# A change to a kernel

A Trainium2 kernel in raw Bass. Each change is traced through the code before it is run; then its result is given, and at the end why.

## The inputs

The reference program's inputs, by name, type and shape:

~~~text
L0_attn_x: float32 [4, 512, 128]
L0_attn_w_qkv: float32 [128, 384]
L0_attn_w_proj: float32 [128, 128]
L0_ffn_Wg: float32 [8, 128, 128]
L0_ffn_Wu: float32 [8, 128, 128]
L0_ffn_Wd: float32 [8, 128, 128]
L0_ffn_Wr: float32 [128, 8]
L0_ffn_temperature: float32 [1]
L1_attn_Wq: float32 [128, 128]
L1_attn_bq: float32 [128]
L1_attn_Wk: float32 [128, 128]
L1_attn_bk: float32 [128]
L1_attn_Wv: float32 [128, 128]
L1_attn_bv: float32 [128]
L1_attn_Wo: float32 [128, 128]
L1_attn_bo: float32 [128]
L1_ffn_router_w: float32 [32, 128]
L1_ffn_router_bias: float32 [32]
L1_ffn_gate_w: float32 [32, 128, 128]
L1_ffn_up_w: float32 [32, 128, 128]
L1_ffn_down_w: float32 [32, 128, 128]
L1_ffn_sgate_w: float32 [512, 128]
L1_ffn_sup_w: float32 [512, 128]
L1_ffn_sdown_w: float32 [128, 512]
~~~

## The kernel

This version passes the check below. Parts that the changes do not touch are left out, as marked.

~~~python
import math
from contextlib import ExitStack
import numpy as np
import concourse.bass as bass
from concourse import mybir
F32 = mybir.dt.float32
F32R = mybir.dt.float32r
U32 = mybir.dt.uint32
I32 = mybir.dt.int32
ALU = mybir.AluOpType
ACT = mybir.ActivationFunctionType
AX = mybir.AxisListType.X
P = 128
class Signal:
    def __init__(self, sem, step=1):
        self.sem, self.step, self.base = sem, step, 0
        self.inc = sem, step
    def __call__(self, n):
        return self.sem, self.base + n * self.step
    def ends(self, n):
        self.base += n * self.step
def build(nc, a, out):
    B, S, D = a["x"].shape
    T = B * S
    NT = T // P
    TB = S // P
    GW = 4 * P
    NG = T // GW
    PE, DVE, SCL, POOL, SP = nc.tensor, nc.vector, nc.scalar, nc.gpsimd, nc.sync
    with ExitStack() as ctx:
        def sb(name, shape, dt=F32, scope=ctx):
            return scope.enter_context(nc.sbuf_tensor(name, shape, dt))
        def signal(name, step=1):
            return Signal(ctx.enter_context(nc.semaphore(name)), step)
        banks = ctx.enter_context(nc.psum_tensor("banks", [P, 8, 512], F32))
        bank = [banks[:, n, :] for n in range(8)]
# ... lines 37 to 47 left out
        ones, before = sb("ones", [P, P]), sb("before", [P, P])
# ... lines 49 to 135 left out
        def DV(instruction):
            instruction.then_inc(*dve_chain.inc)
            links["dve"] += 1
            DVE.wait_ge(*dve_chain(links["dve"]))
        def PO(instruction):
            instruction.then_inc(*pool_chain.inc)
            links["pool"] += 1
            POOL.wait_ge(*pool_chain(links["pool"]))
        def keep_busy(n, b):
            for _ in range(n):
                PE.matmul(b[:, 0:3 * D], ident[:, :], wqkv[:, :], start=True, stop=True)
        def keep_warm(n, b):
            for _ in range(n):
                PE.matmul(b[:, 0:P], ident[:, :], ident[:, :], start=True, stop=True)
# ... lines 150 to 157 stand in the diff
                for t in ts:
                    last = DVE.bn_stats(out=stats[:, t, :], in_=x[:, t, :])
                DV(last)
                for t in ts:
# ... lines 162 to 164 left out
            def power(self, g):
                r = rstd[:, 4 * g:4 * g + 4]
                POOL.wait_ge(*var_ready(self.order[g] + 1))
                POOL.tensor_tensor(r, r, mhalf[:, 4 * g:4 * g + 4], ALU.pow).then_inc(*rstd_ready.inc)
            def normalise(self, g):
                DVE.wait_ge(*rstd_ready(self.order[g] + 1))
                if self.first:
                    DVE.wait_ge(*norms[self.first // NG - 1].transposed(g))
                for t in range(4 * g, 4 * g + 4):
# ... lines 174 to 181 stand in the diff
                    last = PE.transpose(bank[b][:, t * P:(t + 1) * P], xn[:, 4 * g + t, :], ident[:, :])
                last.then_inc(*xT_transposed.inc)
            def copy(self, g, b=6):
# ... lines 185 to 194 stand in the diff
                self.w = sb(f"w{name}", [P, 3, P], F32, scope)
                self.high, self.low = (sb(f"w_{n}{name}", [P, 2, P], F32R, scope) for n in ("high", "low"))
        kept = [Expert(f"{n}") for n in range(4)]
        sg = [sb(f"sg{p}", [P, GW]) for p in range(2)]
# ... lines 199 to 203 left out
        scaled_done, wtab_ready, sorted_low_ready = signal("scaled_done"), signal("wtab_ready"), signal("sorted_low_ready")
        gate_done, up_done, down_done = signal("gate_done"), signal("up_done"), signal("down_done")
        silu_done, hidden_done, added = signal("silu_done"), signal("hidden_done"), signal("added")
# ... lines 207 to 210 left out
        top = sb("top", [P, NT, 8])
# ... lines 212 to 214 left out
        class FFN0:
            E = 8
            PARTS = ((0, 1), (1, 2), (2, NG))
            @staticmethod
            def logits(g, norm):
                PE.wait_ge(*norm.ready(g))
# ... lines 221 to 236 left out
            def route(n):
# ... lines 238 to 240 left out
                total, none = (red[k][:, ids] for k in "ab")
# ... lines 242 to 282 left out
        NE, TOPK, SHARED = 32, 4, 4
        ROWS = P // 2
        PAIRS_OF_TILES = (T * TOPK // ROWS + NE) // 2
        QUADS = PAIRS_OF_TILES // 4
# ... lines 287 to 293 left out
        expert_rows = nc.dram_tensor("expert_rows", (TOPK * T + 4 * QUADS * P, D), F32, kind="Internal").ap()
# ... lines 295 to 300 left out
        class Routed:
            loaded = signal("routed_loaded", 16)
            w, scratch = sb("routed_w", [P, NE, 3 * P]), sb("routed_scratch", [P, 64 * P])
        routed = Routed()
        def parts_of(flat):
            taken = [0]
            def part(*shape):
                start = taken[0]
                taken[0] += math.prod(shape)
                piece = flat[:, start:taken[0]]
                return piece if len(shape) == 1 else piece.rearrange("p (a b) -> p a b", b=shape[1])
            return part
        mask_ready, rank_mm, rows_ready, dispatched = signal("mask_ready"), signal("rank_mm"), signal("rows_ready"), signal("dispatched", 16)
# ... lines 314 to 317 left out
        pair_mm, silu_ready, hr_ready, hrT_mm, hrT_ready = (signal(n) for n in ("pair_mm", "silu_ready", "hr_ready", "hrT_mm", "hrT_ready"))
        rows_mm, rows_out_ready = signal("rows_mm"), signal("rows_out_ready")
# ... lines 320 to 325 stand in the diff
        act_register = [SCL.alloc_register(f"act_expert{n}") for n in range(8)]
        act_row_register = [SCL.alloc_register(f"act_row{n}") for n in range(4)]
        sp_register = [SP.alloc_register(f"sp_row{n}") for n in range(16)]
        hot, product, mask = (r[n] for n in "bcd")
# ... lines 330 to 333 left out
        class Sorted:
            def __init__(self, name, scope, norm, splits, steps, ins, outs, following, output=None):
# ... lines 336 to 348 left out
                self.power, self.whole = own_sb("power", [P, 4, TOPK]), own_sb("whole", [P, 4, TOPK])
# ... lines 350 to 352 left out
            SOON = dict(variance=0, normalised=1, transposes=2, copy=3, logits=3, split=4, scores=4, top=4, hot=5, counted=5,
                        exp=5, rank=5, weights=6, rows=6, low=7)
            FIRST_TABLE = (1, 2, 3)
            SPREAD = dict(SOON, top=5, hot=6, counted=6, rank=6, weights=7, rows=7, low=9)
            def scalar_split(self, g):
                cols = slice(g * GW, (g + 1) * GW)
                SCL.wait_ge(*up_done(self.first // NG * (g + 1)))
                SCL.wait_ge(*self.norm.ready(g))
                SCL.copy(x_high[:, cols], xnT[:, cols]).then_inc(*x_high_ready.inc)
# ... lines 362 to 374 stand in the diff
                ts, ids = range(4 * g, 4 * g + 4), slice(4 * g, 4 * g + 4)
                self.norm.statistics(g, updated[g])
                yield "variance"
                self.norm.normalise(g)
                yield "normalised"
                power, whole = self.power[:, :, :], self.whole[:, :, :]
                logits = bank[7][:, 0:P].rearrange("p (t e) -> p t e", e=NE)
# ... lines 382 to 385 left out
                DVE.tensor_tensor(power, top[:, ids, 0:TOPK], top[:, ids, 0:1].broadcast_to([P, 4, TOPK]), ALU.subtract).then_inc(*route_exp_in.inc)
# ... lines 387 to 398 left out
                DVE.tensor_tensor(mask[:, ids, :], product4[:, :, 0, :], product4[:, :, 1, :], ALU.add).then_inc(*mask_ready.inc)
                DVE.wait_ge(*mask_ready(g + 1))
# ... lines 401 to 407 left out
                total = red["a"][:, ids]
# ... lines 409 to 418 left out
                rank = bank[7][:, P:2 * P].rearrange("p (t e) -> p t e", e=NE)
# ... lines 420 to 425 left out
            def vector_low(self, g):
                cols = slice(g * GW, (g + 1) * GW)
                DVE.wait_ge(*x_high_ready(self.splits + g + 1))
                DVE.tensor_tensor(x_low[:, cols], xnT[:, cols], x_high[:, cols], ALU.subtract).then_inc(*sorted_low_ready.inc)
# ... lines 430 to 440 left out
            def tensor_rank(self, g):
                PE.wait_ge(*mask_ready(g + 1))
                rank = bank[7][:, P:2 * P]
# ... lines 444 to 585 left out
            def vector_shared_add(self, g):
                xg = x[:, 4 * g:4 * g + 4, :]
# ... lines 588 to 603 left out
            def tensor_down(self, s, experts):
                g, e = divmod(s - self.first, SHARED)
                PE.wait_ge(*hidden_done(s + 1))
                if e == 0 and g > 1:
                    PE.wait_ge(*shared_added(g - 1))
# ... lines 609 to 616 left out
            def tiles(self, room):
# ... lines 618 to 626 left out
                back = [home.rearrange("p (t n d) -> p t n d", n=TOPK, d=D)
# ... lines 628 to 640 left out
                def quad(signal_of_quad, q):
                    return signal_of_quad(q + 1)
# ... lines 643 to 648 stand in the diff
                                     expert_rows[g * TOPK * GW:(g + 1) * TOPK * GW, :].rearrange("(t p n) d -> p t (n d)", p=P, n=TOPK)
                                     ).then_inc(*back_loaded[g].inc)
# ... lines 651 to 653 left out
                    SP.wait_ge(*table_ready(1))
                    load_rows(0)
                    SP.wait_ge(*room)
                    SP.wait_ge(*dispatched(4 * TOPK * (NG - 2)))
                    for q in range(QUADS):
                        if q == HALF_QUADS:
                            SP.wait_ge(*third_dispatched(4 * TOPK))
                        if q == FIRST_QUADS:
                            SP.wait_ge(*table_ready(2))
                            SP.wait_ge(*last_dispatched(4 * TOPK))
                        if q > 2:
                            SP.wait_ge(*quad(tT_mm, q - 3))
                            SP.wait_ge(*goal_ready(q - 2))
                        if q > 0 and q % 2 == 0:
                            load_rows(q)
                        for i in range(3 if q > 2 else 4):
                            for h in range(2):
                                row = SP.snap(sp_register[8 * h + 4 * (q % 2) + i], min_val=0, max_val=NE * T - ROWS)
                                SP.dma_start(tile[q % 3][ROWS * h:ROWS * h + ROWS, i, :], sorted_rows[bass.ds(row, ROWS), :]).then_inc(
# ... lines 673 to 675 left out
                    for p in range(6):
                        SP.wait_ge(*returned[p](4 * len(range(p, BACK_QUADS, 6))))
                    load_back(0)
                    load_back(1)
                    if self.output is not None:
                        for p in range(6):
                            SP.wait_ge(*returned[p](4 * len(range(p, THREE_QUADS, 6))))
                        load_back(2)
                        self.store(0)
                        self.store(1)
                    for p in range(6):
                        SP.wait_ge(*returned[p](4 * len(range(p, QUADS, 6))))
# ... lines 688 to 696 stand in the diff
                            self.following.power(0)
                        POOL.wait_ge(*goal_ready(q + 1))
# ... lines 699 to 702 left out
                def scalar_engine():
# ... lines 704 to 718 left out
                    def silu(q):
                        SCL.wait_ge(*quad(pair_mm, q))
                        if q == 0:
                            SCL.wait_ge(*hidden_done(self.now))
# ... lines 723 to 768 left out
                def vector_engine():
# ... lines 770 to 774 left out
                    def goals(q):
                        rows, js = tile[q % 3], slice(4 * q, 4 * q + 4)
# ... lines 777 to 831 left out
                    else:
                        self.vector_sum(0)
                        for s in late:
                            self.vector_shared(s)
                            g, e = divmod(s - self.first, SHARED)
                            if s == self.now:
                                self.vector_sum(1)
                            if g == 3 and e == 0:
# ... lines 840 to 847 stand in the diff
                    def transposes(q):
                        PE.wait_ge(*loaded(q))
                        for i in range(4):
                            last = PE.transpose(bank[q % 2][:, i * P:(i + 1) * P], tile[q % 3][:, i, 0:D], ident[:, :])
                        last.then_inc(*tT_mm.inc)
# ... lines 853 to 859 left out
                    def weights(q, i, h, cols):
# ... lines 861 to 863 left out
                    def gate_up_rows(q):
                        PE.wait_ge(*odd_ready(q + 1))
                        for i in range(4):
                            for h in range(2):
                                rows = slice(i * P + ROWS * h, i * P + ROWS * h + ROWS)
# ... lines 869 to 876 left out
                    def down_rows(q):
                        PE.wait_ge(*quad(hrT_ready, q))
                        for i in range(4):
                            for h in range(2):
                                rows = slice(i * P + ROWS * h, i * P + ROWS * h + ROWS)
# ... lines 882 to 887 left out
                    for n in range(QUADS):
# ... lines 889 to 891 left out
                        elif n:
                            PE.wait_ge(*shared_added(2))
# ... lines 894 to 917 left out
                sync_engine()
                pool_engine()
# ... lines 920 to 927 stand in the diff
                dispatched.ends(4 * TOPK * (NG - 2))
                third_dispatched.ends(4 * TOPK)
                last_dispatched.ends(4 * TOPK)
# ... lines 931 to 938 left out
                for s in back_loaded:
                    s.ends(1)
            def store(self, g):
                SP.wait_ge(*self.combined[g])
                SP.dma_start(self.output[:, 4 * g:4 * g + 4, :], x[:, 4 * g:4 * g + 4, :]).then_inc(*stored.inc)
# ... lines 944 to 979 stand in the diff
            for s in (gate_done, up_done, down_done, silu_done, hidden_done):
                s.ends(steps)
            for s in (w_high_ready, w_low_ready):
                s.ends(sum(loaded))
# ... lines 984 to 987 left out
        def load_experts(experts, source, n):
            for e, expert in enumerate(experts):
                SP.dma_start(expert.w[:, :, :], source[e:e + 1, :, :, :].rearrange("o p k n -> p (o k) n")).then_inc(*expert_loaded[n].inc)
        def high_part(expert, i):
            SCL.wait_ge(*expert_loaded[i // 4](4))
            SCL.copy(expert.high[:, :, :], expert.w[:, 0:2, :]).then_inc(*w_high_ready.inc)
        def low_part(expert, i, engine=POOL):
            engine.wait_ge(*w_high_ready(i + 1))
            engine.tensor_tensor(expert.low[:, :, :], expert.w[:, 0:2, :], expert.high[:, :, :], ALU.subtract).then_inc(*w_low_ready.inc)
        def ffn0(updated, outer, norm, srt=None, following=None):
# ... lines 998 to 1004 left out
            rows, STEPS = FFN0.E, NG * FFN0.E
# ... lines 1006 to 1024 left out
            def add(engine, s):
                g = s // rows
                xg = x[:, 4 * g:4 * g + 4, :]
# ... lines 1028 to 1031 left out
            def sync_engine():
# ... lines 1033 to 1039 left out
                if srt:
                    for c in range(8):
                        SP.dma_start(routed.w[:, 4 * c:4 * c + 4, :], a["ffn1_w"][4 + 4 * c:8 + 4 * c, :, :, :]
                                     .rearrange("e k c n -> k e (c n)")).then_inc(*routed.loaded.inc)
            def pool_engine():
                def low(g):
# ... lines 1046 to 1059 left out
                for s in range(POOL_ADDS):
# ... lines 1061 to 1067 left out
                    if srt and s == rows - 1:
                        srt.norm.power(0)
                    for g in range(NG - 1):
                        if following and s == rows * (g + 1) + 1:
# ... lines 1072 to 1079 stand in the diff
                norm.copy(0)
                SCL.wait_ge(*norm.ready(0))
                SCL.copy(x_high[:, 0:GW], xnT[:, 0:GW]).then_inc(*x_high_ready.inc)
# ... lines 1083 to 1090 left out
                def scale(s):
# ... lines 1092 to 1101 left out
                for s in range(now):
                    if s < STEPS:
                        SCL.wait_ge(*gate_done(s + 1))
                        if s > 1:
                            SCL.wait_ge(*hidden_done(s - 1))
# ... lines 1107 to 1127 left out
            def vector_engine():
                def split(g):
# ... lines 1130 to 1285 left out
        def attn0(updated, scope, norm):
# ... lines 1287 to 1517 left out
                def evict_k(b):
                    DVE.wait_ge(*k_mm(b + 1))
                    DVE.tensor_copy(kT[:, b * S:(b + 1) * S], bank[3 * (b % 2) + 1][:, :]).then_inc(*k_ready.inc)
# ... lines 1521 to 1651 left out
                def reciprocals(b):
                    DVE.wait_ge(*sv_mm(2 * b + 2))
                    DVE.reciprocal(R1[:, :], bank[2][:, 0:P]).then_inc(*total_ready.inc)
# ... lines 1655 to 1658 left out
                def residual(b):
                    xb = x[:, b * TB:(b + 1) * TB, :]
                    DVE.wait_ge(*pr_mm(b + 1))
                    DVE.tensor_tensor(xb, bank[2][:, :].rearrange("p (j d) -> p j d", d=D), xb, ALU.add).then_inc(*res_done.inc)
# ... lines 1663 to 1677 left out
            def tensor_engine():
# ... lines 1679 to 1743 left out
                def values3(q):
                    PE.wait_ge(*e3t_ready(4 * q + 2))
                    PE.wait_ge(*e3t_ready(4 * q + 3))
                    for j in range(TB):
                        for i in range(4 * q, 4 * q + 4):
                            b, k, rows = item(i)
# ... lines 1750 to 1778 left out
                def scores1(i):
# ... lines 1780 to 1788 left out
                    rows = slice(b * S + t * P, b * S + (t + 1) * P)
# ... lines 1790 to 1851 left out
                def output(b):
                    PE.wait_ge(*svT_ready(b + 1))
                    for j in range(TB):
                        last = PE.matmul(bank[2][:, j * P:(j + 1) * P], svT[b % 2][:, j * P:(j + 1) * P], wproj[:, :], start=True, stop=True)
                    last.then_inc(*pr_mm.inc)
# ... lines 1857 to 1865 left out
                for b in range(B + 1):
# ... lines 1867 to 1869 left out
                    def turned(n):
                        if TURNED[b][n]:
                            turn_maxima(*TURNED[b][n])
# ... lines 1873 to 1917 left out
        def attn1(earlier, outer, norm, srt):
# ... lines 1919 to 1921 left out
            NW = 2 * S // P - 1
            HALVES = [range(0, NW, 2), range(1, NW, 2)]
            WA = len(HALVES[0])
            SC = 1.0 / math.sqrt(8.0)
            Ew, EwT = ([own(f"{n}{h}", [P, len(HALVES[h]), P]) for h in range(2)] for n in ("Ew", "EwT"))
            mw, sw = own("mw", [P, B, NW]), own("sw", [P, B, NW])
            oT, qT, kT = zip(*([own(f"{n}{p}", [P, S]) for n in ("oT", "qT1", "kT1")] for p in range(2)))
            vw1 = own("vw1", [P, (NW + 1) * D])
# ... lines 1930 to 1952 stand in the diff
                    SCL.activation(qT[b % 2][:, :], bank[0][:, :], ACT.Identity, bias=bq1[:, 0:1], scale=SC).then_inc(*q_ready.inc)
                def evict_k(b):
                    SCL.wait_ge(*k_mm(b + 1))
                    SCL.activation(kT[b % 2][:, :], bank[1][:, :], ACT.Identity, bias=bk1[:, 0:1]).then_inc(*k_ready.inc)
                def evict_v(b, parts=(0, 1)):
                    for h, n in ((0, 4), (1, NW - 4)):
                        if h not in parts:
                            continue
                        SCL.wait_ge(*v_mm(2 * b + h + 1))
                        SCL.copy(vw[b % 2][:, 4 * h * D:(4 * h + n) * D], bank[2 + h][:, 0:n * P]).then_inc(*v_ready.inc)
                def exp(b, h):
                    SCL.wait_ge(*mw_ready(2 * b + h + 1))
                    if b > 0:
                        SCL.wait_ge(*ewT_mm(2 * b + h - 1))
                    for k in range(len(HALVES[h])):
                        w = WA * h + k
                        last = SCL.activation(Ew[h][:, k, :], bank[h][:, k * P:(k + 1) * P], ACT.Exp, bias=mw[:, b, w:w + 1],
                                              accum_out=sw[:, b, w:w + 1])
                    last.then_inc(*ew_ready.inc)
                def evict(b, h):
                    SCL.wait_ge(*ewT_mm(2 * b + h + 1))
                    if b > 0:
                        SCL.wait_ge(*ov_mm(2 * b + h - 1))
                    SCL.copy(EwT[h][:, :, :].rearrange("p w q -> p (w q)"), bank[2 + h][:, 0:len(HALVES[h]) * P]).then_inc(*ewT_ready.inc)
                def averages(b):
                    bo, o = bank[4 + b % 2], oT[b % 2]
                    SCL.wait_ge(*ov_mm(2 * b + 2))
                    if b > 1:
                        SCL.wait_ge(*res_done(b - 1))
                    SCL.activation(o[:, 0:64], bo[:, 0:64], ACT.Identity, bias=bv1[:, 0:1])
                    SCL.activation(o[:, 64:S - 64], bo[:, 64:S - 64], ACT.Identity, bias=bv1[:, 0:1], scale=0.5)
                    SCL.activation(o[:, S - 64:S], bo[:, S - 64:S], ACT.Identity, bias=bv1[:, 0:1]).then_inc(*oT_ready.inc)
                SCL.wait_ge(*bias_ready(1))
                SCL.activation(primed[:, :], off_center[:, :], ACT.Exp)
# ... lines 1987 to 2015 stand in the diff
                    srt.scalar_shared(s)
                    if s == LATE["copy"]:
                        srt.norm.copy(LAST)
# ... lines 2019 to 2022 left out
            def vector_engine():
                def maximum(b, h):
                    k = len(HALVES[h])
                    DVE.wait_ge(*sc_mm(2 * b + h + 1))
                    DVE.tensor_reduce(out=mw[:, b, WA * h:WA * h + k], in_=bank[h][:, 0:k * P].rearrange("p (w c) -> p w c", c=P),
                                      axis=AX, op=ALU.max, negate=True).then_inc(*mw_ready.inc)
                def scale(b, h):
                    k = len(HALVES[h])
                    total = sw[:, b, WA * h:WA * h + k]
                    DVE.wait_ge(*ew_ready(2 * b + h + 1))
                    DV(DVE.reciprocal(total, total))
                    DVE.tensor_tensor(Ew[h][:, :, :], Ew[h][:, :, :], total.unsqueeze(2).broadcast_to([P, k, P]), ALU.mult).then_inc(*ew_scaled.inc)
                def residual(b):
                    xs = x[:, b * TB:(b + 1) * TB, :]
                    DVE.wait_ge(*po_mm(b + 1))
                    DVE.tensor_tensor(xs, bank[6][:, :].rearrange("p (j d) -> p j d", d=D), xs, ALU.add).then_inc(*res_done.inc)
                pieces = [srt.vector_group(b, done) for b in range(B)]
                tables, srt.rest_of_vector = srt.vector_first_table(), srt.vector_rest_table()
                def routed_piece(b, piece):
                    assert next(pieces[b]) == piece
                def last_shared_add():
                    xg = x[:, 3 * TB:4 * TB, :]
# ... lines 2045 to 2092 stand in the diff
                    if g and e == 0:
                        srt.vector_shared_add(g - 1)
                    for piece in Sorted.VECTOR[1:]:
# ... lines 2096 to 2104 left out
            def tensor_engine():
# ... lines 2106 to 2108 left out
                def project_q(b):
                    PE.wait_ge(*norm.ready(b))
                    if b:
                        PE.wait_ge(*ew_ready(2 * b - 1))
                    PE.matmul(bank[0][:, :], wq1[:, :], columns(b), start=True, stop=True).then_inc(*q_mm.inc)
                def project_k(b):
                    if b:
                        PE.wait_ge(*ew_ready(2 * b))
                    PE.matmul(bank[1][:, :], wk1[:, :], columns(b), start=True, stop=True).then_inc(*k_mm.inc)
                def project_v(b, parts=(0, 1)):
# ... lines 2119 to 2127 left out
                def scores(b, h):
                    PE.wait_ge(*q_ready(b + 1))
                    PE.wait_ge(*k_ready(b + 1))
                    for k, w in enumerate(HALVES[h]):
                        win = slice(w * 64, w * 64 + P)
                        last = PE.matmul(bank[h][:, k * P:(k + 1) * P], qT[b % 2][:, win], kT[b % 2][:, win], start=True, stop=True)
# ... lines 2134 to 2140 stand in the diff
                def values(b, h):
                    bo = bank[4 + b % 2]
                    PE.wait_ge(*ewT_ready(2 * b + h + 1))
                    if b > 1:
                        PE.wait_ge(*oT_ready(b - 1))
                    for k, w in enumerate(HALVES[h]):
# ... lines 2147 to 2153 stand in the diff
                    PE.wait_ge(*bank6_free[b])
                    PE.matmul(bank[6][:, :], ones[:, :], bo1[:, :].unsqueeze(1).broadcast_to([P, TB, D]), start=True, stop=False,
# ... lines 2156 to 2161 left out
                def last_shared_down(e):
                    PE.wait_ge(*hidden_done(e + 1 - SHARED))
                    for j in range(4):
                        last = PE.matmul(bank[5][:, j * P:(j + 1) * P], hT[e % 2][:, j * P:(j + 1) * P], kept[e].w[:, 2, :],
                                         start=False, stop=e == j == SHARED - 1, skip_group_check=True)
                    last.then_inc(*down_done.inc)
                tables, srt.rest_of_tensor = srt.tensor_first_table(), srt.tensor_rest_table()
                PE.wait_ge(*silu_done(-1))
                project_q(0)
                PE.wait_ge(*silu_done(0))
# ... lines 2172 to 2214 stand in the diff
                        srt.tensor_gate_up(s + 1, kept)
                    if s == LATE["transposes"]:
                        srt.norm.transposes(LAST, 3)
# ... lines 2218 to 2244 left out
        with ExitStack() as scope:
            one = Sorted("0", scope, norms[3], NG, 32, 3, 9, norms[4])
            ffn0(updated, scope, norms[2], srt=one)
# ... lines 2248 to 2255 stand in the diff
    import concourse.bacc as _bacc
    from concourse import mybir as _mybir
# ... lines 2258 to 2260 left out
    rows = lambda w: w.reshape(4, P, w.shape[1])
# ... lines 2262 to 2283 left out
~~~

## The check

Each version is built for the chip and then run in the instruction-level simulator with its race detector on. The run must end, and the outputs must be finite and agree with the reference within bounds. A version can fail by a data race, a semaphore race, a deadlock, NaN or inf, wrong values, a read of memory that it has not written, or a refusal by the build. The simulator fills memory that was never written with NaN and refuses most reads of bytes that still belong to an earlier tile.

## Change 1, to the kernel above

~~~diff
--- before.py
+++ after.py
@@ -150,8 +150,9 @@
         var_ready, rstd_ready, xn_ready = signal("var_ready"), signal("rstd_ready"), signal("xn_ready")
         xT_transposed, xT_ready = signal("xT_transposed"), signal("xT_ready")
         class Norm:
-            def __init__(self, first, order=None):
+            def __init__(self, first, order=None, turn=None):
                 self.first, self.order = first, order or range(first, first + NG)
+                self.turn = turn or self.order
             def statistics(self, g, ready):
                 ts = range(4 * g, 4 * g + 4)
                 DVE.wait_ge(*ready)
@@ -174,8 +175,8 @@
                     last = DVE.tensor_scalar(xn[:, t, :], x[:, t, :], mv[:, t, 0:1], rstd[:, t:t + 1], ALU.subtract, ALU.mult)
                 last.then_inc(*xn_ready.inc)
             def transposes(self, g, meanwhile=0, b=6):
-                if self.order[g]:
-                    PE.wait_ge(*xT_ready(self.order[g]))
+                if self.turn[g]:
+                    PE.wait_ge(*xT_ready(self.turn[g]))
                 keep_busy(meanwhile, bank[6])
                 PE.wait_ge(*xn_ready(self.order[g] + 1))
                 for t in range(4):
@@ -185,10 +186,10 @@
                 SCL.wait_ge(*self.transposed(g))
                 SCL.copy(xnT[:, g * GW:(g + 1) * GW], bank[b][:, :]).then_inc(*xT_ready.inc)
             def transposed(self, g):
-                return xT_transposed(self.order[g] + 1)
+                return xT_transposed(self.turn[g] + 1)
             def ready(self, g):
-                return xT_ready(self.order[g] + 1)
-        norms = [Norm(NG * n) for n in range(4)] + [Norm(16, (16, 17, 19, 21)), Norm(20, (18, 20, 22, 23))]
+                return xT_ready(self.turn[g] + 1)
+        norms = [Norm(NG * n) for n in range(4)] + [Norm(16, (16, 17, 18, 20), (16, 17, 19, 20)), Norm(20, (19, 21, 22, 23), (18, 21, 22, 23))]
         x_high, x_low = sb("x_high", [P, T], F32R), sb("x_low", [P, T], F32R)
         class Expert:
             def __init__(self, name, scope=ctx):
@@ -320,6 +321,7 @@
         back_loaded = [signal(f"back_loaded{g}", 16) for g in range(NG)]
         third_dispatched, last_dispatched = signal("third_dispatched", 16), signal("last_dispatched", 16)
         dispatched_of = [dispatched] * (NG - 2) + [third_dispatched, last_dispatched]
+        last_loaded = signal("last_loaded", 16)
         pair_added, stored = signal("pair_added"), signal("stored", 16)
         shared_added, combined = signal("shared_added"), signal("combined")
         pe_register = [PE.alloc_register(f"pe_expert{n}") for n in range(8)]
@@ -362,13 +364,11 @@
             def scalar_exp(self, g):
                 SCL.wait_ge(*route_exp_in(self.ins + g + 1))
                 SCL.activation(self.power[:, :, :], self.power[:, :, :], ACT.Tanh, scale=0.5).then_inc(*route_exp_done.inc)
-            def pool_dispatch(self, g, power_after, other_after=(), other_norm=None):
+            def pool_dispatch(self, g, power_ahead_of):
                 POOL.wait_ge(*rows_ready(g + 1))
                 for i in range(4 * TOPK):
-                    if i == power_after and g < NG - 1:
-                        self.norm.power(g + 1)
-                    if i in other_after:
-                        other_norm.power(2 + other_after.index(i))
+                    if i in power_ahead_of:
+                        self.norm.power(power_ahead_of[i])
                     POOL.indirect_dma_start(sorted_rows, bass.IndirectOffsetOnAxis(self.row_of[:, g, i:i + 1], 0),
                                             rows_x[:, 4 * g + i // TOPK, :], None).then_inc(*dispatched_of[g].inc)
             def vector_group(self, g, updated):
@@ -643,6 +643,7 @@
                 def loaded(q):
                     return tile_loaded[q % 3](8 * (q // 3) + 8)
                 SPLIT_AT = 12
+                LAST_HALVES = ((slice(0, 2), back_loaded[3]), (slice(2, 4), last_loaded))
                 def sync_engine():
                     def load_back(g):
                         SP.dma_start(back[g].rearrange("p t n d -> p t (n d)"),
@@ -688,9 +689,15 @@
                     SP.wait_ge(*quad(rows_mm, QUADS - 1))
                     if self.output is None:
                         load_back(2)
-                    load_back(3)
-                    if self.output is not None:
+                        load_back(3)
+                    else:
+                        rows = expert_rows[3 * TOPK * GW:4 * TOPK * GW, :].rearrange("(t p n) d -> p t (n d)", p=P, n=TOPK)
+                        for ts, half_loaded in LAST_HALVES:
+                            SP.dma_start(back[3][:, ts, :, :].rearrange("p t n d -> p t (n d)"), rows[:, ts, :]).then_inc(*half_loaded.inc)
                         self.store(2)
+                        for n, (ts, _) in enumerate(LAST_HALVES):
+                            SP.wait_ge(*combined(4 + n))
+                            SP.dma_start(self.output[:, 12 + ts.start:12 + ts.stop, :], x[:, 12 + ts.start:12 + ts.stop, :]).then_inc(*stored.inc)
                 def pool_engine():
                     for q in range(QUADS):
                         if self.following and q == NORM_AT:
@@ -840,8 +847,9 @@
                                 self.vector_shared_add(2)
                             if g == 3 and e == 1:
                                 self.vector_sum(2)
-                        self.vector_sum(3, shared_next=True)
                         self.vector_shared_add(3)
+                        for ts, half_loaded in LAST_HALVES:
+                            self.vector_sum(3, ts, half_loaded(1))
                 def tensor_engine():
                     PE.wait_ge(*table_ready(1))
                     PE.wait_ge(*routed.loaded(8))
@@ -920,8 +928,9 @@
                 scalar_engine()
                 vector_engine()
                 tensor_engine()
-                for s in (mask_ready, rank_mm, rows_ready, shared_added, combined, sorted_low_ready):
+                for s in (mask_ready, rank_mm, rows_ready, shared_added, sorted_low_ready):
                     s.ends(NG)
+                combined.ends(NG - 1)
                 pair_added.ends(2)
                 for s in (count_mm, tiles_ready, upto_mm, spread_ready, spread_mm, table_ready):
                     s.ends(2)
@@ -944,36 +953,36 @@
             def pool_pair(self, g):
                 POOL.wait_ge(*self.back_here[g])
                 POOL.tensor_tensor(self.pair[g], self.back[g][:, :, 2, :], self.back[g][:, :, 3, :], ALU.add).then_inc(*pair_added.inc)
-            def vector_sum(self, g, shared_next=False):
-                for _ in self.vector_sums(g, shared_next):
+            def pool_combine(self, g):
+                xg, b, pair = x[:, 4 * g:4 * g + 4, :], self.back[g], self.pair[g]
+                POOL.wait_ge(*self.back_here[g])
+                PO(POOL.tensor_tensor(pair, b[:, :, 2, :], b[:, :, 3, :], ALU.add))
+                PO(POOL.tensor_tensor(pair, b[:, :, 0, :], pair, ALU.add))
+                PO(POOL.tensor_tensor(pair, b[:, :, 1, :], pair, ALU.add))
+                POOL.wait_ge(*self.shared[g])
+                POOL.tensor_tensor(xg, pair, xg, ALU.add).then_inc(*pair_added.inc)
+                self.combined[g] = self.paired[g]
+            def vector_sum(self, g, ts=slice(0, 4), landed=None):
+                for _ in self.vector_sums(g, ts, landed):
                     pass
-            def vector_sums(self, g, shared_next=False):
-                xg, b = x[:, 4 * g:4 * g + 4, :], self.back[g]
-                DVE.wait_ge(*self.back_here[g])
-                if not shared_next:
-                    DVE.wait_ge(*self.shared[g])
-                half = routed.scratch[:, (36 + 8 * (g % 2)) * P:(44 + 8 * (g % 2)) * P].rearrange("p (t n d) -> p t n d", n=2, d=D)
+            def vector_sums(self, g, ts=slice(0, 4), landed=None):
+                xg, b = x[:, 4 * g + ts.start:4 * g + ts.stop, :], self.back[g][:, ts, :, :]
+                DVE.wait_ge(*(landed or self.back_here[g]))
+                DVE.wait_ge(*self.shared[g])
+                half = routed.scratch[:, (36 + 8 * (g % 2)) * P:(44 + 8 * (g % 2)) * P].rearrange("p (t n d) -> p t n d", n=2, d=D)[:, ts, :, :]
                 DV(DVE.tensor_tensor(half, b[:, :, 0:2, :], b[:, :, 2:4, :], ALU.add))
                 yield
                 DV(DVE.tensor_tensor(xg, half[:, :, 0, :], xg, ALU.add))
-                last = DVE.tensor_tensor(xg, half[:, :, 1, :], xg, ALU.add)
-                if shared_next:
-                    DV(last)
-                    self.combined[g] = self.shared[g]
-                else:
-                    last.then_inc(*combined.inc)
+                DVE.tensor_tensor(xg, half[:, :, 1, :], xg, ALU.add).then_inc(*combined.inc)
                 yield
             def vector_combine(self, g):
                 xg, b = x[:, 4 * g:4 * g + 4, :], self.back[g]
                 DVE.wait_ge(*self.back_here[g])
                 DVE.wait_ge(*self.shared[g])
                 DV(DVE.tensor_tensor(xg, b[:, :, 0, :], xg, ALU.add))
-                yield
                 DV(DVE.tensor_tensor(xg, b[:, :, 1, :], xg, ALU.add))
-                yield
                 DVE.wait_ge(*self.paired[g])
                 DVE.tensor_tensor(xg, self.pair[g], xg, ALU.add).then_inc(*combined.inc)
-                yield
         def stage_ends(splits, steps, loaded, ins, outs):
             for s in (x_high_ready, logits_done):
                 s.ends(splits)
@@ -1072,8 +1081,8 @@
                             following.power(g)
                 if srt:
                     POOL.wait_ge(*zeroed(NE))
-                    for g, transfers in enumerate((6, 4, 3, 0)):
-                        srt.pool_dispatch(g, transfers)
+                    for g, power_ahead_of in enumerate(({6: 1}, {4: 2}, {3: 3}, {})):
+                        srt.pool_dispatch(g, power_ahead_of)
             def scalar_engine():
                 if first:
                     SCL.activation(primed[:, :], off_center[:, :], ACT.Silu)
@@ -1930,23 +1939,26 @@
             own("returns", [P, 8 * P])
             vw = [own("vw0", [P, (NW + 1) * D]), vw1]
             sc_mm, mw_ready, ew_ready, ew_scaled = (signal(n) for n in ("sc_mm", "mw_ready", "ew_ready", "ew_scaled"))
+            sums_ready, ew_divided = signal("sums_ready"), signal("ew_divided")
             ewT_mm, ewT_ready, ov_mm, oT_ready, po_mm = (signal(n) for n in ("ewT_mm", "ewT_ready", "ov_mm", "oT_ready", "po_mm"))
             done = [res_done(b + 1) for b in range(B)]
             steps = 4 * SHARED
-            LATE = dict(normalised=1, transposes=2, copy=2, logits=3, split=3, scores=3, top=4, hot=4, counted=4, exp=4, rank=5,
-                        weights=5, rows=5, low=6)
+            LATE = dict(normalised=2, transposes=3, copy=3, logits=4, split=4, scores=4, top=5, hot=5, counted=5, exp=5, rank=6,
+                        weights=6, rows=6, low=7)
             FIRST_TABLE = (0, 1, 2)
             now = srt.now
             LAST = B - 1
             def pool_engine():
                 norm.power(1)
                 earlier.pool_pair(2)
+                earlier.pool_combine(3)
+                norm.power(2)
                 srt.norm.power(0)
-                earlier.pool_pair(3)
-                srt.pool_dispatch(0, 8, (3, 9), norm)
-                srt.pool_dispatch(1, 1)
-                srt.pool_dispatch(2, 1)
-                srt.pool_dispatch(3, 0)
+                norm.power(3)
+                srt.pool_dispatch(0, {6: 1})
+                srt.pool_dispatch(1, {2: 2, 12: 3})
+                srt.pool_dispatch(2, {})
+                srt.pool_dispatch(3, {})
             def scalar_engine():
                 def evict_q(b):
                     SCL.wait_ge(*q_mm(b + 1))
@@ -1987,29 +1999,52 @@
                 evict_q(0)
                 evict_k(0)
                 evict_v(0, (0,))
-                for b in range(B):
-                    if b:
-                        srt.norm.copy(b - 1)
+                def divide(b, h):
+                    SCL.wait_ge(*sums_ready(2 * b + h - 1))
+                    for k in range(len(HALVES[h])):
+                        w = WA * h + k
+                        last = SCL.mul(Ew[h][:, k, :], Ew[h][:, k, :], sw[:, b, w:w + 1])
+                    last.then_inc(*ew_divided.inc)
+                exp(0, 0)
+                exp(0, 1)
+                evict_v(0, (1,))
+                evict(0, 0)
+                evict(0, 1)
+                norm.copy(1)
+                averages(0)
+                SCL.wait_ge(*earlier.back_here[2])
+                evict_q(1)
+                evict_k(1)
+                evict_v(1)
+                srt.norm.copy(0)
+                exp(1, 0)
+                exp(1, 1)
+                srt.scalar_exp(0)
+                norm.copy(2)
+                divide(1, 0)
+                divide(1, 1)
+                evict_q(2)
+                evict(1, 0)
+                evict(1, 1)
+                srt.scalar_split(0)
+                averages(1)
+                evict_k(2)
+                evict_v(2)
+                norm.copy(3, 7)
+                for b in (2, 3):
                     exp(b, 0)
+                    srt.norm.copy(b - 1)
                     exp(b, 1)
-                    if b == 0:
-                        evict_v(0, (1,))
-                    if b:
-                        srt.scalar_exp(b - 1)
-                        srt.scalar_split(b - 1)
-                        if b == 2:
-                            norm.copy(3)
+                    divide(b, 0)
+                    srt.scalar_exp(b - 1)
+                    divide(b, 1)
+                    if b < LAST:
+                        evict_q(b + 1)
                     evict(b, 0)
                     evict(b, 1)
-                    if b == 0:
-                        norm.copy(1)
+                    srt.scalar_split(b - 1)
                     averages(b)
-                    if b == 0:
-                        SCL.wait_ge(*earlier.back_here[2])
-                    if b == 1:
-                        norm.copy(2, 7)
                     if b < LAST:
-                        evict_q(b + 1)
                         evict_k(b + 1)
                         evict_v(b + 1)
                 for s in range(now):
@@ -2045,48 +2080,45 @@
                     DVE.wait_ge(*down_done(0))
                     DVE.scalar_tensor_tensor(out=xg, in0=bank[5][:, :].rearrange("p (j d) -> p j d", d=D), scalar=0.5,
                                              in1=xg, op0=ALU.mult, op1=ALU.add).then_inc(*shared_added.inc)
-                third, fourth = earlier.vector_combine(2), earlier.vector_combine(3)
+                def reciprocals(b, h):
+                    total = sw[:, b, WA * h:WA * h + len(HALVES[h])]
+                    DVE.wait_ge(*ew_ready(2 * b + h + 1))
+                    DVE.reciprocal(total, total).then_inc(*sums_ready.inc)
                 norm.normalise(1)
                 maximum(0, 0)
                 maximum(0, 1)
                 scale(0, 0)
                 scale(0, 1)
                 last_shared_add()
-                for b in range(B):
-                    if b:
-                        maximum(b, 0)
-                        maximum(b, 1)
-                        if b == 1:
-                            next(third)
-                        elif b == 2:
-                            norm.normalise(3)
-                        for piece in ("scores", "top"):
-                            routed_piece(b - 1, piece)
-                        if b > 1:
-                            scale(b, 0)
-                            scale(b, 1)
-                        for piece in ("hot", "counted", "weights", "rows"):
-                            routed_piece(b - 1, piece)
-                        if b == 1:
-                            scale(b, 0)
-                            scale(b, 1)
-                            next(third)
-                            norm.statistics(2, earlier.combined[2])
-                            for _ in fourth:
-                                pass
-                            norm.normalise(2)
+                earlier.vector_combine(2)
+                norm.statistics(2, earlier.combined[2])
+                residual(0)
+                routed_piece(0, "variance")
+                norm.normalise(2)
+                routed_piece(0, "normalised")
+                maximum(1, 0)
+                maximum(1, 1)
+                norm.statistics(3, earlier.combined[3])
+                routed_piece(0, "scores")
+                reciprocals(1, 0)
+                reciprocals(1, 1)
+                for piece in ("top", "hot", "counted", "weights", "rows"):
+                    routed_piece(0, piece)
+                norm.normalise(3)
+                residual(1)
+                routed_piece(1, "variance")
+                for b in (2, 3):
+                    maximum(b, 0)
+                    maximum(b, 1)
+                    routed_piece(b - 1, "normalised")
+                    srt.vector_low(b - 2)
+                    reciprocals(b, 0)
+                    reciprocals(b, 1)
+                    for piece in ("scores", "top", "hot", "counted", "weights", "rows"):
+                        routed_piece(b - 1, piece)
                     residual(b)
                     routed_piece(b, "variance")
-                    if b == 0:
-                        next(third)
-                    elif b == 1:
-                        norm.statistics(3, earlier.combined[3])
-                    if b > 1:
-                        srt.vector_low(b - 1)
-                    if b < LAST:
-                        routed_piece(b, "normalised")
-                    if b == 1:
-                        srt.vector_low(0)
+                srt.vector_low(2)
                 for s in range(now):
                     srt.vector_shared(s)
                     g, e = divmod(s, SHARED)
@@ -2134,7 +2166,7 @@
                     last.then_inc(*sc_mm.inc)
                 def turned(b, h):
                     PE.wait_ge(*v_ready(2 * b + 2))
-                    PE.wait_ge(*ew_scaled(2 * b + h + 1))
+                    PE.wait_ge(*(ew_divided(2 * b + h - 1) if b else ew_scaled(h + 1)))
                     for k in range(len(HALVES[h])):
                         last = PE.transpose(bank[2 + h][:, k * P:(k + 1) * P], Ew[h][:, k, :], ident[:, :])
                     last.then_inc(*ewT_mm.inc)
@@ -2147,7 +2179,7 @@
                         last = PE.matmul(bo[:, w * 64:w * 64 + P], vw[b % 2][:, w * D:(w + 1) * D], EwT[h][:, k, :],
                                          start=(h == k == 0), stop=(h == 1 and k == NW - WA - 1), skip_group_check=True)
                     last.then_inc(*ov_mm.inc)
-                bank6_free = (norm.ready(1), srt.norm.ready(0), norm.ready(3), srt.norm.ready(2))
+                bank6_free = (norm.ready(1), norm.ready(2), srt.norm.ready(1), srt.norm.ready(2))
                 def output(b):
                     if b == 0:
                         PE.wait_ge(*bias_ready(1))
@@ -2172,43 +2204,50 @@
                 project_k(0)
                 PE.wait_ge(*hidden_done(-1))
                 project_v(0, (0,))
-                for b in range(B):
+                scores(0, 0)
+                scores(0, 1)
+                norm.transposes(1)
+                PE.wait_ge(*hidden_done(0))
+                project_v(0, (1,))
+                last_shared_down(2)
+                last_shared_down(3)
+                turned(0, 0)
+                turned(0, 1)
+                values(0, 0)
+                values(0, 1)
+                output(0)
+                project_q(1)
+                project_k(1)
+                project_v(1)
+                for b in range(1, B):
                     scores(b, 0)
                     scores(b, 1)
-                    if b == 0:
-                        norm.transposes(1)
-                        PE.wait_ge(*hidden_done(0))
-                        project_v(0, (1,))
-                        last_shared_down(2)
-                        last_shared_down(3)
-                    else:
-                        srt.norm.transposes(b - 1)
-                        srt.tensor_logits(b - 1)
-                        if b == 2:
-                            norm.transposes(3)
-                        keep_busy(2, bank[5 - b % 2])
+                    srt.norm.transposes(b - 1)
+                    if b == 2:
+                        PE.wait_ge(*norm.ready(3))
+                    srt.tensor_logits(b - 1)
+                    if b == 1:
+                        norm.transposes(2)
+                    keep_busy(2, bank[5 - b % 2])
+                    if b < LAST:
+                        project_q(b + 1)
+                    turned(b, 0)
                     if b == 1:
                         srt.tensor_rank(0)
                         PE.wait_ge(*earlier.shared[3])
-                    turned(b, 0)
                     turned(b, 1)
                     values(b, 0)
-                    values(b, 1)
                     if b > 1:
                         srt.tensor_rank(b - 1)
-                    if b == 1:
-                        output(1)
-                        norm.transposes(2, 0, 7)
-                        project_q(2)
-                    else:
-                        if 0 < b < LAST:
-                            project_q(b + 1)
-                        output(b)
-                    if b == 0:
-                        project_q(1)
+                    values(b, 1)
                     if b < LAST:
                         project_k(b + 1)
+                    output(b)
+                    if b < LAST:
                         project_v(b + 1)
+                    if b == 1:
+                        PE.wait_ge(*rows_ready(1))
+                        norm.transposes(3, 0, 7)
                 srt.tensor_gate_up(0, kept)
                 for s in range(now):
                     if s < now - 1:
@@ -2248,8 +2287,7 @@
         with ExitStack() as scope:
             two = Sorted("1", scope, norms[5], 0, 0, 0, 0, None, out.rearrange("b (t p) d -> p (b t) d", p=P))
             attn1(one, scope, norms[4], two)
-        two.store(3)
-        SP.wait_ge(*stored(NG))
+        SP.wait_ge(*stored(NG + 1))
 _X = "x wqkv wproj Wr temp WrT rbias Wq Wk Wv Wo bq bk bv bo ffn0_w ffn1_w".split()
 def kernel(**inputs):
     import numpy as _np
~~~

### Trace

1. Hunks in order.
- Norm gains `turn`, which indexes `xT_transposed` and `xT_ready`; `order` keeps var, rstd and xn.
- norms[4] and norms[5] get new tuples.
- New signal `last_loaded`.
- `pool_dispatch` takes a dict.
- `LAST_HALVES` splits the last load, sum and store.
- The last shared add moves ahead of the last sum.
- `combined.ends` becomes NG - 1.
- New `pool_combine`. `vector_sums` takes `ts`. `vector_combine` loses its yields.
- attn1 gets new Pool, Scalar, Vector and Tensor orders, `sums_ready`, `ew_divided`, LATE one step later, and a new `bank6_free`.
- The final wait is `stored(NG + 1)`.

2. Do the `order` numbers match Vector and Pool?
- Vector statistics: norm 2 (18), srt 0 (19), norm 3 (20), srt 1 (21), then 22 and 23.
- Normalise runs norm 2, srt 0, norm 3, srt 1, the same sequence.
- Pool powers: `norm.power(2)`, `srt.norm.power(0)`, `norm.power(3)`, then srt 1 in dispatch 0, and srt 2 and 3 in dispatch 1. All three agree with (16,17,18,20) and (19,21,22,23).

3. Do the `turn` numbers match?
- PE transposes: norm 1 (17), srt 0 (18), norm 2 (19), norm 3 (20), srt 1 (21), 22, 23.
- Scalar copies: `norm.copy(1)`, `srt.norm.copy(0)`, `norm.copy(2)`, `norm.copy(3, 7)`, `srt.norm.copy(1)`, and so on. These match.
- Each xn overwrite by srt's norm waits `norms[4].transposed(g)`, now by turn. For g=2 that is count 20, which is norm 2's transposition.

4. Bank 6.
- `srt.norm.transposes(0)` follows output(0). It waits xn_ready(20), which Vector raises after residual(0), because variance 0 waits `res_done(1)`.
- `norm.transposes(2)` waits xT_ready(19), the copy of srt 0.
- output(1) waits `norm.ready(2)`. output(2) waits `srt.norm.ready(1)`, and output(3) `srt.norm.ready(2)`.
- `srt.norm.transposes(1)` waits xn_ready(22), after variance 1 and so after residual(1).
- Late transposes at s=3 run keep_busy on bank 6 before the xn wait. `tensor_down` for earlier steps needs `hidden_done`, which the Vector shared steps appear to raise after residual(3). The old step 2 was tighter.

5. Bank 7. `norm.transposes(3, 0, 7)` covers all 512 columns, where logits 0 and rank 0 lay. It follows `PE.wait_ge(*rows_ready(1))`, so Vector has derived rows 0 from both. The next PE write is `tensor_logits(1)`, behind `PE.wait_ge(*norm.ready(3))`. No two engines meet there.

6. Banks 4 and 5. At b=1 keep_busy writes bank 4, read by averages(0). Scalar issues averages(0) before copy 0 of srt, and output(0) uses its oT; output's remaining wait lines are left out. values(1,0) writes bank 5 after `PE.wait_ge(*earlier.shared[3])`, so last_shared_add has read it. `turned(1, 0)`, now ahead of that wait, touches only bank 2.

7. Softmax division.
- `divide(1,0)` waits sums_ready(1), (1,1) waits 2, (2,0) waits 3, (3,1) waits 6. Vector raises six.
- The reciprocal waits ew_ready(2b+h+1), so Scalar's exp writes of Ew and sw are complete before divide reads them.
- `turned(b,h)` waits ew_divided(2b+h-1), the same numbers; b=0 keeps `ew_scaled(h + 1)`, with two increments.
- exp(b,h) overwrites Ew behind ewT_mm(2b+h-1), after the transposes.
- `SCL.mul` gets a [P,1] fp32 SBUF column. The Trainium skill's ScalarE page allows scale as a per-partition pointer, so the operand is legal if the wrapper accepts it.

8. Can b=1 cycle?
- PE: scores, srt transposes 0, logits 0, norm transposes 2, project_q(2), turned(1,0), rank 0, turned(1,1), values, project_k, output.
- Scalar: srt copy 0, exp(1,0), exp(1,1), scalar_exp(0), copy 2, divides, evict_q(2), evicts, split, averages.
- Vector: normalise 2, normalise srt 0, maxima, scores, reciprocals, top onward.
- scalar_exp(0) needs Vector's scores work, which needs logits 0; both come earlier. project_q(2) needs copy 2, which is after scalar_exp(0), and nothing before it needs project_q. Vector's rows need rank 0, behind turned(1,0), which needs divide(1,0) and v_ready(4). Both are reachable.
- Vector's normalise 3 then feeds `transposes(3)`, after rows_ready(1). No cycle.

9. b=2 and b=3. exp(2,0) needs maximum(2,0), which needs scores(2,0), after transposes 3. Copy srt 1 needs rstd 21, from Pool in dispatch 0 at i=6, which needs only rows_ready(1) and variance 1. exp(2,1) follows that copy, and Vector's reciprocals come after `normalised`, so there is no loop. Power 3 at dispatch 1, i=12 waits for variance 3. Vector's normalise srt 2 needs power 2 at i=2, which precedes it, and nothing up to variance 3 needs dispatch 2. `vector_low(0)` at b=2 needs `scalar_split(0)`, issued by Scalar before averages(1).

10. q, k and v reuse. project_q(b+1) waits ew_ready(2b+1), so bank 0 was read by both maximum and exp. evict_q(3) writes qT[1] after scores(1). vw[0] is rewritten after averages(1), which waits ov_mm(4).

11. `pool_combine(3)`. The pair chain uses PO waits, and x[12:16] is written after `shared[3]`. Statistics 3 waits `combined[3] = self.paired[3]`. pair_added gets 2 increments, matching `ends(2)`. That assignment occurs when pool_engine is traced; the call order in attn1 is left out, while tiles traces Pool before Vector. The placement of `pair` is also left out. All-SBUF operands suit GPSIMD.

12. combined. Stage one increments 2 in tiles and 1 in `vector_combine(2)`, making 3 = NG-1. Stage two increments for groups 0, 1, 2 and two halves. SP waits `combined(4)` and `combined(5)`, exact. The generator became a plain function and is called plainly.

13. Last halves. back_loaded[3] has base 16 and last_loaded 0; each half waits its own semaphore. The sum waits `self.shared[g]`, and `vector_shared_add(3)` now precedes it. Slices of half, back and x are disjoint. Stores total 3+2 = 5, and the end waits stored(5).

14. LATE. Steps reach 7. `elif n: PE.wait_ge(*shared_added(2))` and the g==3 branches suggest that more than seven steps run in attn1, though `now` is set in unseen lines. Relative order is kept: PE transposes and Scalar copy both at 3, logits at 4. Three semaphores are added, and the total cannot be formed.

15. Weighing. No printed line gives a fault. The riskiest new access is norm 3's transpose across all of bank 7, closed by `rows_ready(1)` before it and `norm.ready(3)` after it. The residue is the unseen place of `pair`, the number of semaphores and the `SCL.mul` wrapper. The forecast is a pass.

Verdict before the run: it passes the check (chance of passing: 82 in 100).

### Result

The version passed the check. It also gave the right result on a Trainium2 chip.

## Why change 1 passed

A near version failed with a semaphore race:

~~~text
SemaphoreRace: DVE (I-15896) waits for semaphore $168 back_loaded3 >= 32, which can be met by SP (I-13956) (incremented it to 32) and also by SP (I-13957) (incremented it to 48): on hardware the wait may pass after either.
~~~

From that version to this one:

~~~diff
--- before.py
+++ after.py
@@ -322,4 +322,5 @@
         third_dispatched, last_dispatched = signal("third_dispatched", 16), signal("last_dispatched", 16)
         dispatched_of = [dispatched] * (NG - 2) + [third_dispatched, last_dispatched]
+        last_loaded = signal("last_loaded", 16)
         pair_added, stored = signal("pair_added"), signal("stored", 16)
         shared_added, combined = signal("shared_added"), signal("combined")
@@ -643,5 +644,5 @@
                     return tile_loaded[q % 3](8 * (q // 3) + 8)
                 SPLIT_AT = 12
-                LAST_HALVES = (slice(0, 2), slice(2, 4))
+                LAST_HALVES = ((slice(0, 2), back_loaded[3]), (slice(2, 4), last_loaded))
                 def sync_engine():
                     def load_back(g):
@@ -692,8 +693,8 @@
                     else:
                         rows = expert_rows[3 * TOPK * GW:4 * TOPK * GW, :].rearrange("(t p n) d -> p t (n d)", p=P, n=TOPK)
-                        for ts in LAST_HALVES:
-                            SP.dma_start(back[3][:, ts, :, :].rearrange("p t n d -> p t (n d)"), rows[:, ts, :]).then_inc(*back_loaded[3].inc)
+                        for ts, half_loaded in LAST_HALVES:
+                            SP.dma_start(back[3][:, ts, :, :].rearrange("p t n d -> p t (n d)"), rows[:, ts, :]).then_inc(*half_loaded.inc)
                         self.store(2)
-                        for n, ts in enumerate(LAST_HALVES):
+                        for n, (ts, _) in enumerate(LAST_HALVES):
                             SP.wait_ge(*combined(4 + n))
                             SP.dma_start(self.output[:, 12 + ts.start:12 + ts.stop, :], x[:, 12 + ts.start:12 + ts.stop, :]).then_inc(*stored.inc)
@@ -848,6 +849,6 @@
                                 self.vector_sum(2)
                         self.vector_shared_add(3)
-                        for n, ts in enumerate(LAST_HALVES):
-                            self.vector_sum(3, ts, back_loaded[3](n + 1))
+                        for ts, half_loaded in LAST_HALVES:
+                            self.vector_sum(3, ts, half_loaded(1))
                 def tensor_engine():
                     PE.wait_ge(*table_ready(1))
~~~

The easiest place to break is the split load of `back[3]`. SP issues both half loads with no wait between them, so two DMAs are in flight while DVE waits for the first half.

In the near version both halves increment `back_loaded[3]`, whose base is 16 after stage one. The first half takes it to 32 and the second to 48. DVE's first wait is `>= 32`, and the message says either SP increment (I-13956 or I-13957) can meet it. The likely damage is a sum over tiles 0 and 1 before they have landed.

Here `LAST_HALVES = ((slice(0, 2), back_loaded[3]), (slice(2, 4), last_loaded))` gives each half its own semaphore. `half_loaded(1)` is 32 on `back_loaded[3]` and 16 on `last_loaded`, each met only by its own DMA's full 16. The rule comes from the message and from the Trainium skill's DMA page: one semaphore per in-flight slot, since completions of two DMAs can mix.

The new attn1 order also holds. `norm.transposes(3, 0, 7)` overwrites bank 7 behind `PE.wait_ge(*rows_ready(1))`, and logits 1 wait for `norm.ready(3)`.

The trace in hindsight. The forecast was right. Step 13 decided it: it found base 16 on `back_loaded[3]`, 0 on `last_loaded`, and one semaphore per half. It did not say why a shared semaphore would fail, and step 15 ranked bank 7 as the riskiest access instead. Step 4's "appear to raise after residual(3)", step 6 on output's remaining waits, step 11 on tracing order and the place of `pair`, and step 14 on `now` rest on left-out lines. The pass settles in the simulator the doubts on semaphore count, `SCL.mul` and `pair`; the chip run gave the right result as well. Step 6 checked `keep_busy` only at b=1.

To carry over. When one DMA is split into two that are in flight together and each part is waited for separately, check that each part increments its own semaphore, and that the wait value includes that semaphore's base from earlier stages.
